# A change to a kernel

A Trainium2 kernel in Tile for eight cores. Each change is traced through the code before it is run; then its result is given, and at the end why.

## The inputs

From the reference program:

~~~python
kernel_name = 'mk_prb_d1_jaxref_r4_92c536'
~~~

The reference program's inputs, by name, type and shape, before any split over the cores:

~~~text
L0_attn_x: bfloat16 [4, 1024, 256]
L0_attn_W_qkv: bfloat16 [256, 768]
L0_attn_b_qkv: bfloat16 [768]
L0_attn_W_out: bfloat16 [256, 256]
L0_attn_b_out: bfloat16 [256]
L0_ffn_w_gate: bfloat16 [16, 256]
L0_ffn_w1_e: bfloat16 [16, 128, 256]
L0_ffn_w3_e: bfloat16 [16, 128, 256]
L0_ffn_w2_e: bfloat16 [16, 256, 128]
L0_ffn_w1_s: bfloat16 [256, 256]
L0_ffn_w3_s: bfloat16 [256, 256]
L0_ffn_w2_s: bfloat16 [256, 256]
~~~

## The kernel

This version passes the check below.

~~~python
import contextlib
import numpy as np
import ml_dtypes
import concourse.bass as bass
import concourse.tile as tile
from concourse import mybir
AF = mybir.ActivationFunctionType
OP = mybir.AluOpType
BF = mybir.dt.bfloat16
F32 = mybir.dt.float32
I32 = mybir.dt.int32
AX = mybir.AxisListType
ET = mybir.EngineType
C0 = 54.0
BMAX = 128.0
MMAX = 10.0
def input_shard_spec():
    return {"L0_attn_x": (("core_a", "core_b"), None, None)}
NCB = 128 + 4 * 128 + 8 + 64
def _tables():
    bf = ml_dtypes.bfloat16
    cb = np.zeros((128, NCB), np.float32)
    cb[:, :128] = np.eye(128)
    for gg in range(2):
        for j in range(4):
            for r in range(16):
                src = 16 * (4 * gg + j)
                cb[src + r, 128 + gg * 256 + 32 * j + r] = 1.0
                rot, sg = (r + 8, -1.0) if r < 8 else (r - 8, 1.0)
                cb[src + rot, 128 + gg * 256 + 128 + 32 * j + r] = sg
                cb[src + r, 640 + 4 * gg + j] = 1.0
                for hg in range(2):
                    g = 2 * hg + gg
                    cb[32 * j + r, 648 + g * 16 + 4 * g + j] = 1.0
    cf = np.zeros((128, 16), np.float32)
    for v in range(4):
        cf[32 * v : 32 * v + 32, v % 2] = 1.0
        cf[32 * v : 32 * v + 32, 2 + v % 2] = -1.0
        cf[32 * v + 16, 4] = -4.0 * C0
        cf[32 * v + 16, 5] = 1.0
    inv = 1.0 / 10000.0 ** (np.arange(0, 16, 2, dtype=np.float64) / 16)
    ang = np.arange(1024)[None, :] * inv[:, None]
    cos, sin = np.cos(ang), np.sin(ang)
    tb = np.zeros((128, 2, 1024), np.float32)
    for p in range(128):
        tb[p, 0] = cos[p % 8]
        tb[p, 1] = sin[p % 8]
    return cb.astype(bf), cf, tb.astype(bf)
def kernel(tc: tile.TileContext, ins: dict, outs: list) -> None:
    nc = tc.nc
    cb_np, cf_np, tb_np = _tables()
    cb_d = nc.inline_tensor(cb_np, name="cbt")
    cf_d = nc.inline_tensor(cf_np, name="cft")
    tb_d = nc.inline_tensor(tb_np, name="ropet")
    x2 = ins["L0_attn_x"][0]
    wqkv, bqkv = ins["L0_attn_W_qkv"], ins["L0_attn_b_qkv"]
    wout, bout = ins["L0_attn_W_out"], ins["L0_attn_b_out"]
    wg = ins["L0_ffn_w_gate"]
    w1e, w3e, w2e = ins["L0_ffn_w1_e"], ins["L0_ffn_w3_e"], ins["L0_ffn_w2_e"]
    w1s, w3s, w2s = ins["L0_ffn_w1_s"], ins["L0_ffn_w3_s"], ins["L0_ffn_w2_s"]
    out = outs[0]
    with contextlib.ExitStack() as es:
        cp = es.enter_context(tc.sbuf_pool(name="const", bufs=1))
        wk = es.enter_context(tc.sbuf_pool(name="work", bufs=3))
        pp = es.enter_context(tc.psum_pool(name="ps", bufs=2))
        dp = es.enter_context(tc.tile_pool(name="dram", bufs=1, space=bass.MemoryType.DRAM))
        BUFS = {"s": 2, "g": 1, "u": 1, "a0": 1, "a1": 1}
        def ps(shape, dtype, tag, name):
            return pp.tile(shape, dtype, tag=tag, bufs=BUFS[tag], name=name)
        xt = cp.tile([128, 8, 256], BF, name="xt")
        cb = cp.tile([128, NCB], BF, name="cb")
        brow = cp.tile([6, 128], BF, name="brow")
        cf = cp.tile([128, 16], F32, name="cf")
        wn = cp.tile([128, 2, 768], BF, name="wn")
        tb = cp.tile([128, 2, 1024], BF, name="tb")
        bor = cp.tile([1, 256], BF, name="bor")
        wo = cp.tile([128, 2, 256], BF, name="wo")
        w1T = cp.tile([128, 2, 18 * 128], BF, name="w1T")
        w3T = cp.tile([128, 2, 18 * 128], BF, name="w3T")
        wx = cp.tile([128, 2, 18 * 128], BF, name="wx")
        w2T = cp.tile([128, 18, 256], BF, name="w2T")
        wgT = cp.tile([128, 2, 16], BF, name="wgT")
        xrT = cp.tile([128, 2, 512], BF, name="xrT")
        tq = cp.tile([128, 2, 512], BF, name="tq")
        xo = cp.tile([128, 4, 256], BF, name="xo")
        ones = cp.tile([128, 128], BF, name="ones")
        warm = cp.tile([128, 1], F32, name="warm")
        epst = cp.tile([128, 1], F32, name="epst")
        zb = cp.tile([128, 512], BF, name="zb")
        w1f = w1e[:, :, :].rearrange("e f h -> (e f) h")
        w3f = w3e[:, :, :].rearrange("e f h -> (e f) h")
        w2f = w2e[:, :, :].rearrange("e h f -> (e h) f")
        with tc.manual_schedule(engines={ET.SP, ET.Activation, ET.Pool, ET.DVE}):
            for b in range(2):
                nc.scalar.dma_start(out=xt[:, 4 * b : 4 * b + 4, :], in_=x2[b * 512 : (b + 1) * 512, :].rearrange("(t p) c -> p t c", p=128))
            nc.gpsimd.dma_start(out=cb[:], in_=cb_d[:, :])
            nc.gpsimd.dma_start(out=brow[:], in_=bqkv[:].rearrange("(o n) -> o n", n=128))
            nc.scalar.dma_start(out=cf[:], in_=cf_d[:, :])
            nc.scalar.dma_start(out=wn[:], in_=wqkv[:, :].rearrange("(k p) n -> p k n", p=128))
            nc.scalar.dma_start(out=tb[:], in_=tb_d[:, :, :])
            nc.vector.memset(epst[:], 1e-5)
            nc.vector.memset(zb[:], 0.0)
            nc.vector.memset(ones[:], 1.0)
            nc.scalar.activation(out=warm[:], in_=epst[:], func=AF.Sqrt)
            pid = nc.partition_id()
            half = pid % 2
            own = half * 512
            nc.gpsimd.dma_start(out=tq[:], in_=tb_d[:, :, bass.ds(own, 512)])
            nc.gpsimd.dma_start(out=wo[:], in_=wout[:, :].rearrange("(k p) n -> p k n", p=128))
            nc.gpsimd.dma_start(out=bor[:], in_=bout[:].rearrange("(o n) -> o n", o=1))
            nc.gpsimd.dma_start(out=xo[:], in_=x2[bass.ds(own, 512), :].rearrange("(t p) c -> p t c", p=128))
            nc.sync.dma_start_transpose(out=xrT[:], in_=x2[bass.ds(own, 512), :])
            nc.sync.dma_start_transpose(out=wgT[:], in_=wg[:, :])
            nc.sync.dma_start_transpose(out=w1T[:, :, 2048:2304], in_=w1s[:, :])
            nc.sync.dma_start_transpose(out=w3T[:, :, 2048:2304], in_=w3s[:, :])
            nc.sync.dma_start_transpose(out=w2T[:, 16:18, :], in_=w2s[:, :])
            def swap(c0, c1):
                nc.sync.dma_start(out=wx[0:64, :, c0:c1], in_=w1T[64:128, :, c0:c1])
                nc.sync.dma_start(out=wx[64:128, :, c0:c1], in_=w3T[0:64, :, c0:c1])
            for q in range(4):
                nc.sync.dma_start_transpose(out=w1T[:, :, q * 512 : (q + 1) * 512], in_=w1f[q * 512 : (q + 1) * 512, :])
                nc.sync.dma_start_transpose(out=w3T[:, :, q * 512 : (q + 1) * 512], in_=w3f[q * 512 : (q + 1) * 512, :])
                if q == 0:
                    swap(2048, 2304)
                nc.sync.dma_start_transpose(
                    out=w2T[:, q * 4 : (q + 1) * 4, :].rearrange("p e h -> p (e h)").rearrange("p (o n) -> p o n", o=1),
                    in_=w2f[q * 1024 : (q + 1) * 1024, :],
                )
                if q > 0:
                    swap(q * 512 - 512, q * 512)
            swap(1536, 2048)
        ident = cb[:, 0:128]
        bm8 = cb[:, 640:648]
        def sel(gg, s):
            return cb[:, 128 + gg * 256 + s * 128 : 256 + gg * 256 + s * 128]
        acc = [ps([128, 512], F32, f"a{r}", f"acc{r}") for r in range(2)]
        for r in range(2):
            nc.tensor.matmul(acc[r][:], lhsT=zb[64 * r : 64 * r + 64, 0:128], rhs=zb[64 * r : 64 * r + 64, :], start=True, stop=True)
        mv = cp.tile([128, 8, 2], F32, name="mv")
        rstd = cp.tile([128, 8], F32, name="rstd")
        nmr = cp.tile([128, 8], F32, name="nmr")
        xn = cp.tile([128, 8, 256], BF, name="xn")
        xnT = cp.tile([128, 2, 1024], BF, name="xnT")
        bcol = cp.tile([128, 8], F32, name="bcol")
        with tc.manual_schedule(engines={ET.PE, ET.Activation, ET.DVE}):
            def warmup(k):
                for i in range(k):
                    nc.tensor.matmul(acc[i % 2][:], lhsT=zb[:, 0:128], rhs=zb[:], start=True, stop=True)
            warmup(28)
            pb = ps([128, 8], BF, "g", "pb")
            nc.tensor.transpose(pb[:, 0:6], brow[:], ident[0:6, 0:6])
            st = cp.tile([128, 8, 6], F32, name="st")
            def stats(i):
                nc.vector.bn_stats(out=st[:, i, :], in_=xt[:, i, :])
            def aggr(i):
                nc.vector.bn_aggr(out=mv[:, i, :], in_=st[:, i, :])
            def root(b):
                sl = slice(4 * b, 4 * b + 4)
                nc.scalar.activation(out=rstd[:, sl], in_=mv[:, sl, 1], func=AF.Sqrt, bias=epst[:])
            def norm(b):
                sl = slice(4 * b, 4 * b + 4)
                nc.vector.reciprocal(out=rstd[:, sl], in_=rstd[:, sl])
                nc.vector.scalar_tensor_tensor(out=nmr[:, sl], in0=mv[:, sl, 0], scalar=-1.0, in1=rstd[:, sl], op0=OP.mult, op1=OP.mult)
                for i in range(4 * b, 4 * b + 4):
                    nc.vector.tensor_scalar(
                        out=xn[:, i, :], in0=xt[:, i, :], scalar1=rstd[:, i : i + 1], scalar2=nmr[:, i : i + 1],
                        op0=OP.mult, op1=OP.add,
                    )
            def tpose(b):
                for k in range(2):
                    pt = ps([128, 512], BF, "gu"[k], "pt")
                    for i in range(4):
                        nc.tensor.transpose(pt[:, i * 128 : (i + 1) * 128], xn[:, 4 * b + i, k * 128 : (k + 1) * 128], ident)
                    if b == 1 and k == 0:
                        nc.vector.tensor_copy(out=xnT[:, k, b * 512 : (b + 1) * 512], in_=pt[:])
                    else:
                        nc.scalar.copy(out=xnT[:, k, b * 512 : (b + 1) * 512], in_=pt[:])
            stats(0)
            for i in range(1, 8):
                stats(i)
                aggr(i - 1)
                if i == 4:
                    root(0)
            aggr(7)
            root(1)
            nc.scalar.activation(out=warm[:], in_=rstd[:, 7:8], func=AF.Tanh)
            norm(0)
            tpose(0)
            warmup(4)
            norm(1)
            nc.vector.tensor_copy(out=bcol[:, 0:6], in_=pb[:, 0:6])
            tpose(1)
        xoT = cp.tile([128, 2, 512], BF, name="xoT")
        nc.vector.tensor_copy(out=xoT[:], in_=xnT[:, :, bass.ds(own, 512)])
        xs = cp.tile([128, 2, 512], BF, name="xs")
        nc.gpsimd.dma_start(out=xs[0:64], in_=xoT[64:128])
        nc.gpsimd.dma_start(out=xs[64:128], in_=xoT[0:64])
        Qz = cp.tile([128, 4, 2, 512], BF, name="Qz")
        Kf = cp.tile([128, 4, 1024], BF, name="Kf")
        sq = [cp.tile([128, 1536], BF, name=f"sq{h}") for h in range(2)]
        ksum = cp.tile([128, 4], F32, name="ksum")
        krs, qrs = {}, {}
        def prep_a(hg):
            kqb = wk.tile([128, 1536], BF, name="kqb", bufs=2)
            kb, qb = kqb[:, 512:1536], kqb[:, 0:512]
            kr = wk.tile([128, 2, 1024], BF, name="kr", bufs=2)
            pk = ps([128, 2, 512], F32, "s", "pk")
            for hf in range(2):
                hs = slice(hf * 512, (hf + 1) * 512)
                for k in range(2):
                    nc.tensor.matmul(pk[:, hf, :], lhsT=wn[:, k, 256 + hg * 128 : 384 + hg * 128], rhs=xnT[:, k, hs], start=(k == 0), stop=(k == 1))
                nc.scalar.activation(out=kb[:, hs], in_=pk[:, hf, :], func=AF.Identity, bias=bcol[:, 2 + hg : 3 + hg])
                nc.vector.tensor_tensor(out=kr[:, :, hs], in0=kb[:, hs].unsqueeze(1).to_broadcast([128, 2, 512]), in1=tb[:, :, hs], op=OP.mult)
            pq = ps([128, 512], F32, "g", "pq")
            for k in range(2):
                nc.tensor.matmul(pq[:], lhsT=wn[:, k, hg * 128 : (hg + 1) * 128], rhs=xoT[:, k, :], start=(k == 0), stop=(k == 1))
            nc.scalar.activation(out=qb, in_=pq[:], func=AF.Identity, bias=bcol[:, hg : hg + 1])
            qr = wk.tile([128, 2, 512], BF, name="qr", bufs=2)
            nc.vector.tensor_tensor(out=qr[:], in0=qb.unsqueeze(1).to_broadcast([128, 2, 512]), in1=tq[:], op=OP.mult)
            (nc.gpsimd if hg == 0 else nc.vector).tensor_tensor(out=sq[hg][:], in0=kqb[:], in1=kqb[:], op=OP.mult)
            krs[hg], qrs[hg] = kr, qr
        def prep_b(hg):
            kr, qr = krs[hg], qrs[hg]
            for gg in range(2):
                g = 2 * hg + gg
                pk2 = ps([128, 2, 512], F32, "s", "pk2")
                for hf in range(2):
                    hs = slice(hf * 512, (hf + 1) * 512)
                    for s in range(2):
                        nc.tensor.matmul(pk2[:, hf, :], lhsT=sel(gg, s), rhs=kr[:, s, hs], start=(s == 0), stop=(s == 1))
                nc.scalar.activation(out=Kf[:, g, :], in_=pk2[:].rearrange("p a b -> p (a b)"), func=AF.Identity, bias=cf[:, 5:6], accum_out=ksum[:, g : g + 1])
                pq2 = ps([128, 512], F32, "u", "pq2")
                for s in range(2):
                    nc.tensor.matmul(pq2[:], lhsT=sel(gg, s), rhs=qr[:, s, :], start=(s == 0), stop=(s == 1))
                Qf = wk.tile([128, 512], BF, name="Qf", bufs=2)
                nc.vector.tensor_scalar(out=Qf[:], in0=pq2[:], scalar1=cf[:, 4:5], scalar2=None, op0=OP.add)
                for jj in range(2):
                    nc.vector.tensor_scalar(out=Qz[:, g, jj, :], in0=Qf[:], scalar1=cf[:, jj : jj + 1], scalar2=None, op0=OP.mult)
        def guard():
            pn = ps([128, 12, 16], F32, "s", "pn")
            for hg in range(2):
                for i in range(12):
                    nc.tensor.matmul(pn[:, i, hg * 8 : hg * 8 + 8], lhsT=sq[hg][:, i * 128 : (i + 1) * 128], rhs=bm8, start=True, stop=True)
            mx = cp.tile([128, 2, 16], BF, name="mx")
            nc.vector.tensor_reduce(out=mx[:, 0, :], in_=pn[:, 0:4, :].rearrange("p t h -> p h t"), axis=AX.X, op=OP.max)
            nc.vector.tensor_reduce(out=mx[:, 1, :], in_=pn[:, 4:12, :].rearrange("p t h -> p h t"), axis=AX.X, op=OP.max)
            ks2 = cp.tile([128, 4], BF, name="ks2")
            kss = cp.tile([128, 4], F32, name="kss")
            nc.vector.tensor_scalar(out=kss[:], in0=ksum[:], scalar1=BMAX / MMAX / 1024.0, scalar2=None, op0=OP.mult)
            nc.vector.tensor_tensor(out=ks2[:], in0=kss[:], in1=kss[:], op=OP.mult)
            pnt = ps([16, 2, 128], BF, "s", "pnt")
            for s in range(2):
                nc.tensor.transpose(pnt[:, s, :], mx[:, s, :], ident)
            mq = cp.tile([16, 4], F32, name="mq")
            nc.vector.tensor_reduce(out=mq[:, 0:2], in_=pnt[:], axis=AX.X, op=OP.max)
            pkb = ps([16, 8], F32, "s", "pkb")
            for g in range(4):
                nc.tensor.matmul(pkb[:, 0:1], lhsT=cb[:, 648 + g * 16 : 664 + g * 16], rhs=ks2[:, g : g + 1], start=(g == 0), stop=(g == 3))
            nc.vector.tensor_tensor(out=mq[:, 2:3], in0=mq[:, 1:2], in1=pkb[:, 0:1], op=OP.max)
            nc.vector.tensor_tensor(out=mq[:, 3:4], in0=mq[:, 0:1], in1=mq[:, 2:3], op=OP.mult)
            fl = cp.tile([16, 1], BF, name="fl")
            nc.vector.tensor_scalar(out=fl[:], in0=mq[:, 3:4], scalar1=(4.0 * BMAX) ** 2, scalar2=None, op0=OP.is_lt)
            pf = ps([1, 8], F32, "s", "pf")
            nc.tensor.matmul(pf[:, 0:1], lhsT=fl[:], rhs=ones[0:16, 0:1], start=True, stop=True)
            fi = cp.tile([1, 1], I32, name="fi")
            nc.vector.tensor_copy(out=fi[:], in_=pf[:, 0:1])
            good = nc.values_load(fi[0:1, 0:1], engines=[ET.PE, ET.DVE], min_val=0, max_val=16)
            with tc.If(good < 16, preferred_fallthrough_block=False):
                true_max()
        def true_max():
            idf = wk.tile([128, 128], F32, name="idf", bufs=1)
            nc.vector.tensor_copy(out=idf[:], in_=ident)
            M = wk.tile([128, 4, 128], F32, name="M", bufs=1)
            nc.vector.memset(M[:], 0.0)
            for g in range(4):
                for j in range(4):
                    rs = slice(64 * (j // 2), 64 * (j // 2) + 64)
                    for qt in range(4):
                        sp = ps([128, 2, 512], F32, "s", "sp")
                        for hf in range(2):
                            nc.tensor.matmul(sp[:, hf, :], lhsT=Qz[rs, g, j % 2, qt * 128 : (qt + 1) * 128], rhs=Kf[rs, g, hf * 512 : (hf + 1) * 512], start=True, stop=True)
                        nc.vector.tensor_reduce(out=M[:, qt, 32 * j + 16 : 32 * j + 17], in_=sp[:].rearrange("p a b -> p (a b)"), axis=AX.X, op=OP.max)
                MT = ps([128, 512], F32, "g", "MT")
                for qt in range(4):
                    nc.tensor.transpose(MT[:, qt * 128 : (qt + 1) * 128], M[:, qt, :], idf[:])
                for jj in range(2):
                    nc.vector.scalar_tensor_tensor(out=Qz[:, g, jj, :], in0=MT[:], scalar=cf[:, 2 + jj : 3 + jj], in1=Qz[:, g, jj, :], op0=OP.mult, op1=OP.add)
        cbc = [cp.tile([128, 4, 2, 16, 32], BF, name=f"cbc{c}") for c in range(2)]
        def gate():
            pg = ps([128, 128], F32, "u", "pg")
            for i in range(4):
                for k in range(2):
                    nc.tensor.matmul(pg[:, i * 16 : (i + 1) * 16], lhsT=xrT[:, k, i * 128 : (i + 1) * 128], rhs=wgT[:, k, :], start=(k == 0), stop=(k == 1))
            for k in range(2):
                nc.tensor.matmul(pg[:, 64:80], lhsT=ones[:], rhs=wgT[:, k, :], start=(k == 0), stop=(k == 1))
            V, G = nc.vector, nc.gpsimd
            mo = cp.tile([128, 4, 2], F32, name="mo")
            nc.vector.tensor_copy(out=mo[:], in_=mv[:, bass.ds(half * 4, 4), :])
            ro = cp.tile([128, 4], F32, name="ro")
            nc.vector.tensor_copy(out=ro[:], in_=rstd[:, bass.ds(half * 4, 4)])
            pgs = cp.tile([128, 5, 16], F32, name="pgs")
            V.tensor_copy(out=pgs[:], in_=pg[:, 0:80].rearrange("p (t e) -> p t e", e=16))
            lg = cp.tile([128, 4, 16], F32, name="lg")
            G.tensor_tensor(out=lg[:], in0=pgs[:, 4:5, :].to_broadcast([128, 4, 16]), in1=mo[:, :, 0:1].to_broadcast([128, 4, 16]), op=OP.mult)
            G.tensor_tensor(out=lg[:], in0=pgs[:, 0:4, :], in1=lg[:], op=OP.subtract)
            G.tensor_tensor(out=lg[:], in0=lg[:], in1=ro[:].unsqueeze(2).to_broadcast([128, 4, 16]), op=OP.mult)
            nc.scalar.activation(out=lg[:], in_=lg[:], func=AF.Tanh, scale=0.5)
            sc = cp.tile([128, 4, 4, 4], F32, name="sc")
            scf = sc[:].rearrange("p t g e -> p (t g e)")
            G.tensor_scalar(out=scf, in0=lg[:].rearrange("p t e -> p (t e)"), scalar1=0.5, scalar2=0.5, op0=OP.mult, op1=OP.add)
            s2 = scf.rearrange("p (n a b) -> p n a b", a=2, b=2)
            hi = cp.tile([128, 16, 2], F32, name="hi")
            lo = cp.tile([128, 16, 2], F32, name="lo")
            V.tensor_tensor(out=hi[:], in0=s2[:, :, :, 0], in1=s2[:, :, :, 1], op=OP.max)
            V.tensor_tensor(out=lo[:], in0=s2[:, :, :, 0], in1=s2[:, :, :, 1], op=OP.min)
            V.tensor_tensor(out=lo[:], in0=hi[:], in1=lo[:], op=OP.add)
            gs = cp.tile([128, 4, 4], F32, name="gs")
            gsf = gs[:].rearrange("p t g -> p (t g)")
            gt1 = cp.tile([128, 16], F32, name="gt1")
            V.tensor_tensor(out=gt1[:], in0=lo[:, :, 0], in1=lo[:, :, 1], op=OP.max)
            V.tensor_tensor(out=gsf, in0=hi[:, :, 0], in1=hi[:, :, 1], op=OP.add)
            V.tensor_tensor(out=gsf, in0=gsf, in1=gt1[:], op=OP.max)
            rk = cp.tile([128, 4, 4], F32, name="rk")
            cmp_ = cp.tile([128, 4, 4], F32, name="cmp_")
            V.memset(rk[:], 0.0)
            for a in range(4):
                ga = gs[:, :, a : a + 1]
                if a > 0:
                    V.tensor_tensor(out=cmp_[:, :, 0:a], in0=ga.to_broadcast([128, 4, a]), in1=gs[:, :, 0:a], op=OP.is_gt)
                if a < 3:
                    V.tensor_tensor(out=cmp_[:, :, a + 1 : 4], in0=ga.to_broadcast([128, 4, 3 - a]), in1=gs[:, :, a + 1 : 4], op=OP.is_ge)
                V.memset(cmp_[:, :, a : a + 1], 0.0)
                V.tensor_tensor(out=rk[:], in0=rk[:], in1=cmp_[:], op=OP.add)
            al = cp.tile([128, 4, 4], F32, name="al")
            V.tensor_scalar(out=al[:], in0=rk[:], scalar1=1.5, scalar2=None, op0=OP.is_lt)
            mk = cp.tile([128, 4, 16], F32, name="mk")
            mk4 = mk[:].rearrange("p t (g e) -> p t g e", e=4)
            sp1 = cp.tile([128, 4, 4, 4], F32, name="sp1")
            G.tensor_scalar(out=sp1[:].rearrange("p t g e -> p (t g e)"), in0=scf, scalar1=1.0, scalar2=None, op0=OP.add)
            G.tensor_tensor(out=mk4, in0=sp1[:], in1=al[:].unsqueeze(3).to_broadcast([128, 4, 4, 4]), op=OP.mult)
            m8 = cp.tile([128, 4, 8], F32, name="m8")
            rep = cp.tile([128, 4, 16], F32, name="rep")
            for i in range(4):
                V.max(out=m8[:, i, :], in_=mk[:, i, :])
            V.memset(m8[:, :, 4:8], 0.0)
            for i in range(4):
                V.match_replace(out=rep[:, i, :], in_to_replace=m8[:, i, :], in_values=mk[:, i, :], imm_value=-2.0)
            cw = cp.tile([128, 4, 16], F32, name="cw")
            V.scalar_tensor_tensor(out=cw[:], in0=rep[:], scalar=-2.0, in1=sc[:].rearrange("p t g e -> p t (g e)"), op0=OP.is_equal, op1=OP.mult)
            cw4 = cw[:].rearrange("p t (g e) -> p t g e", e=4)
            V.tensor_tensor(out=cw4, in0=cw4, in1=al[:].unsqueeze(3).to_broadcast([128, 4, 4, 4]), op=OP.mult)
            ws = cp.tile([128, 4], F32, name="ws")
            V.tensor_reduce(out=ws[:], in_=cw[:], axis=AX.X, op=OP.add)
            V.tensor_scalar(out=ws[:], in0=ws[:], scalar1=1e-6, scalar2=2.0, op0=OP.add, op1=OP.mult)
            V.reciprocal(out=ws[:], in_=ws[:])
            cwb = cp.tile([128, 4, 16], BF, name="cwb")
            V.tensor_tensor(out=cwb[:], in0=cw[:], in1=ws[:].unsqueeze(2).to_broadcast([128, 4, 16]), op=OP.mult)
            cT = cp.tile([128, 2, 32], BF, name="cT")
            V.transpose(out=cT[:].rearrange("p c k -> p (c k)"), in_=cwb[:].rearrange("p t e -> p (t e)"))
            for c in range(2):
                cd = dp.tile([128, 32], BF, name=f"cd{c}")
                G.dma_start(out=cd[:], in_=cT[:, c, :])
                G.dma_start(
                    out=cbc[c][:].rearrange("p a t e k -> p (a t e k)"),
                    in_=cd[:].rearrange("r k -> (r k)").rearrange("(o n) -> o n", o=1).to_broadcast([128, 4096]),
                )
        Va = cp.tile([128, 8, 16, 17], BF, name="Va")
        nc.gpsimd.memset(Va[:, :, :, 16:17], 1.0)
        def vproj(tiles):
            for i in tiles:
                pv_ = ps([128, 256], F32, "gu"[i % 2], "pv_")
                for k in range(2):
                    nc.tensor.matmul(pv_[:], lhsT=xnT[:, k, i * 128 : (i + 1) * 128], rhs=wn[:, k, 512:768], start=(k == 0), stop=(k == 1))
                dst = Va[:, i, :, 0:16]
                src = pv_[:].rearrange("p (h d) -> p h d", d=16)
                nc.scalar.copy(out=dst, in_=src)
        xres = cp.tile([128, 4, 256], F32, name="xres")
        def residual():
            bvT = cp.tile([128, 2, 128], BF, name="bvT")
            for k in range(2):
                nc.vector.tensor_scalar(out=bvT[:, k, :], in0=ones[:], scalar1=bcol[:, 4 + k : 5 + k], scalar2=None, op0=OP.mult)
            pbo = ps([128, 256], F32, "u", "pbo")
            for k in range(2):
                nc.tensor.matmul(pbo[:], lhsT=bvT[:, k, :], rhs=wo[:, k, :], start=(k == 0), stop=False)
            nc.tensor.matmul(pbo[:], lhsT=ones[0:1, :], rhs=bor[0:1, :], start=False, stop=True)
            brd = cp.tile([128, 256], F32, name="brd")
            nc.scalar.copy(out=brd[:], in_=pbo[:])
            for i in range(4):
                nc.gpsimd.tensor_tensor(out=xres[:, i, :], in0=xo[:, i, :], in1=brd[:], op=OP.add)
        def gu_mm(gp, up, e, a, ts):
            for kk in range(4):
                for r, dst in ((0, gp), (1, up)):
                    src, w = (xoT, (w1T, w3T)[r]) if kk % 2 == r else (xs, wx)
                    rs = slice(64 * r, 64 * r + 64)
                    nc.tensor.matmul(dst[:, a, :], lhsT=w[rs, kk // 2, e * 128 : (e + 1) * 128], rhs=src[rs, kk // 2, ts], start=(kk == 0), stop=(kk == 3))
        def silu_u(gp, up, out_, shape, comb):
            t = wk.tile(shape, BF, name="t")
            nc.scalar.activation(out=t[:], in_=gp[:], func=AF.Tanh, scale=0.5)
            uc = wk.tile(shape, BF, name="uc")
            if comb is None:
                nc.vector.tensor_scalar(out=uc[:], in0=up[:], scalar1=0.5, scalar2=None, op0=OP.mult)
            else:
                nc.vector.tensor_tensor(
                    out=uc[:].rearrange("p e (a k) -> p a e k", k=32), in0=up[:].rearrange("p e (a k) -> p a e k", k=32), in1=comb, op=OP.mult
                )
            av = wk.tile(shape, BF, name="av")
            nc.vector.scalar_tensor_tensor(out=av[:], in0=t[:], scalar=1.0, in1=gp[:], op0=OP.add, op1=OP.mult)
            nc.gpsimd.tensor_tensor(out=out_, in0=av[:], in1=uc[:], op=OP.mult)
        def y_mm(h, a, ts, e):
            for r in range(2):
                rs = slice(64 * r, 64 * r + 64)
                nc.tensor.matmul(acc[r][:, 0:256], lhsT=h[rs, a, ts], rhs=w2T[rs, e, :], start=False, stop=True, skip_group_check=True)
        hsh = [cp.tile([128, 2, 256], BF, name=f"hsh{c}") for c in range(2)]
        class Shared:
            def __init__(self, c):
                self.c = c
            def first(self):
                self.gp = ps([128, 2, 256], F32, "g", "gps")
                self.up = ps([128, 2, 256], F32, "u", "ups")
                gu_mm(self.gp, self.up, 16, 0, slice(self.c * 256, (self.c + 1) * 256))
            def second(self):
                gu_mm(self.gp, self.up, 17, 1, slice(self.c * 256, (self.c + 1) * 256))
                silu_u(self.gp, self.up, hsh[self.c][:], [128, 2, 256], None)
            def third(self):
                pass
        class Group:
            def __init__(self, n):
                self.t, self.q = n // 4, n % 4
                self.ts = slice(self.t * 128, self.t * 128 + 128)
            def first(self):
                self.gp = ps([128, 4, 128], F32, "g", "gp")
                self.up = ps([128, 4, 128], F32, "u", "up")
                for a in range(2):
                    gu_mm(self.gp, self.up, 4 * self.q + a, a, self.ts)
            def second(self):
                for a in range(2, 4):
                    gu_mm(self.gp, self.up, 4 * self.q + a, a, self.ts)
                self.h = wk.tile([128, 4, 128], BF, name="h")
                silu_u(self.gp, self.up, self.h[:], [128, 4, 128], cbc[self.t // 2][:, :, self.t % 2, 4 * self.q : 4 * self.q + 4, :])
            def third(self):
                if self.q == 0:
                    for a in range(2):
                        y_mm(hsh[self.t // 2], a, slice((self.t % 2) * 128, (self.t % 2) * 128 + 128), 16 + a)
                for a in range(4):
                    y_mm(self.h, a, slice(0, 128), 4 * self.q + a)
                if self.q == 3:
                    yx = xres[:, self.t, :]
                    nc.vector.tensor_tensor(out=yx, in0=acc[0][:, 0:256], in1=yx, op=OP.add)
                    nc.vector.tensor_tensor(out=yx, in0=acc[1][:, 0:256], in1=yx, op=OP.add)
                    if self.t < 3:
                        for r in range(2):
                            nc.vector.memset(acc[r][:, 0:256], 0.0)
        mine = [cp.tile([128, 2, 256], BF, name=f"mine{c}") for c in range(2)]
        every = [cp.tile([128, 8, 512], BF, name=f"every{c}") for c in range(2)]
        on = [cp.tile([128, 2, 256], BF, name=f"on{c}") for c in range(2)]
        its = [(c, g, kt) for c in range(2) for g in range(4) for kt in range(8)]
        ptile = {}
        def scores(n):
            c, g, kt = its[n]
            s = ps([128, 2, 512], F32, "s", "s")
            for r in range(2):
                rs = slice(64 * r, 64 * r + 64)
                nc.tensor.matmul(s[:, r, :], lhsT=Kf[rs, g, kt * 128 : (kt + 1) * 128], rhs=Qz[rs, g, :, c * 256 : (c + 1) * 256], start=True, stop=True)
            return s
        def exps(n, s):
            p = wk.tile([128, 4, 256], BF, name="p", bufs=6)
            nc.scalar.activation(out=p[:].rearrange("p j q -> p (j q)"), in_=s[:].rearrange("p a b -> p (a b)"), func=AF.Exp, scale=0.25)
            ptile[n] = p
        def pvs(n):
            c, g, kt = its[n]
            p = ptile.pop(n)
            for j in range(4):
                for q in range(2):
                    o = 256 + (j * 2 + q) * 17
                    for r in range(2):
                        rs = slice(64 * r, 64 * r + 64)
                        nc.tensor.matmul(acc[r][:, o : o + 17], lhsT=p[rs, j, q * 128 : (q + 1) * 128], rhs=Va[rs, kt, 4 * g + j, :], start=False, stop=True, skip_group_check=True)
            if kt == 7:
                pa = wk.tile([128, 4, 2, 17], F32, name="pa")
                paf = pa[:].rearrange("p j q d -> p (j q d)")
                nc.vector.tensor_copy(out=paf, in_=acc[0][:, 256:392])
                if n < 63:
                    nc.vector.memset(acc[0][:, 256:392], 0.0)
                nc.vector.tensor_tensor(out=paf, in0=acc[1][:, 256:392], in1=paf, op=OP.add)
                if n < 63:
                    nc.vector.memset(acc[1][:, 256:392], 0.0)
                rl = wk.tile([128, 4, 2], F32, name="rl")
                nc.vector.reciprocal(out=rl[:], in_=pa[:, :, :, 16])
                for q in range(2):
                    nc.vector.tensor_tensor(
                        out=on[c][:, q, g * 64 : (g + 1) * 64].rearrange("p (j d) -> p j d", d=16), in0=pa[:, :, q, 0:16],
                        in1=rl[:, :, q : q + 1].to_broadcast([128, 4, 16]), op=OP.mult,
                    )
        def outproj(c):
            pt2 = ps([128, 2, 2, 128], BF, "u", "pt2")
            for q in range(2):
                for k in range(2):
                    nc.tensor.transpose(pt2[:, q, k, :], on[c][:, q, k * 128 : (k + 1) * 128], ident)
            oT = wk.tile([128, 2, 2, 128], BF, name="oT", bufs=1)
            nc.vector.tensor_copy(out=oT[:], in_=pt2[:])
            po = ps([128, 2, 256], F32, "g", "po")
            for q in range(2):
                for k in range(2):
                    nc.tensor.matmul(po[:, q, :], lhsT=oT[:, q, k, :], rhs=wo[:, k, :], start=(k == 0), stop=(k == 1))
            nc.vector.tensor_tensor(out=mine[c][:], in0=po[:], in1=xres[:, 2 * c : 2 * c + 2, :], op=OP.add)
        def send(c):
            with tc.collective(replica_groups=[list(range(8))], shared_outs=[every[c][:]], sems=1) as cc:
                (recv,) = cc.sems
                inc = cc.remote_dma_broadcast_einops(every[c][:], mine[c][:].rearrange("p q f -> p (q f)"), remote_sem=recv, repeat="R p f -> S p R f")
                cc.wait_inc(recv, inc, acquire=[every[c][:]])
            ov = out[:, :, :].rearrange("b t f -> (b t) f").rearrange("(r c q p) f -> c p r q f", r=8, c=2, q=2)
            for q in range(2):
                nc.sync.dma_start(out=ov[c][:, :, q, :], in_=every[c][:, :, q * 256 : (q + 1) * 256])
        with tc.manual_schedule(engines={ET.PE}):
            prep_a(0)
            gate()
            prep_a(1)
            warmup(3)
            prep_b(0)
            residual()
            vproj(range(0, 2))
            prep_b(1)
            vproj(range(2, 8))
        guard()
        groups = [Shared(0)] + [Group(n) for n in range(8)] + [Shared(1)] + [Group(n) for n in range(8, 16)]
        at = {}
        for m, gr in enumerate(groups):
            s0 = int(m * 3.3)
            at.setdefault(s0, []).append(gr.first)
            at.setdefault(s0 + 1, []).append(gr.second)
            s2 = s0 + 6
            if s2 % 8 == 1:
                s2 += 1
            at.setdefault(s2, []).append(gr.third)
            if m in (2, 11):
                at[s2].append(lambda c=m // 9, gr=gr: nc.gpsimd.tensor_copy(out=every[c][:, 0, 0:4], in_=gr.h[:, 0, 0:4]))
        with tc.manual_schedule(engines={ET.PE, ET.Activation}):
            exps(0, scores(0))
            for n in range(66):
                if n + 1 < 64:
                    sn = scores(n + 1)
                late = n % 8 < 2
                if 1 <= n <= 64 and not late:
                    pvs(n - 1)
                for f in at.get(n, ()):
                    f()
                if n + 1 < 64:
                    exps(n + 1, sn)
                if 1 <= n <= 64 and late:
                    pvs(n - 1)
                if n == 37:
                    outproj(0)
                    send(0)
            outproj(1)
            send(1)
~~~

## The check

Each version is built for the chip and then run in the instruction-level simulator with its race detector on. The run must end, and the outputs must be finite and agree with the reference within bounds. A version can fail by a data race, a semaphore race, a deadlock, NaN or inf, wrong values, a read of memory that it has not written, or a refusal by the build. The simulator fills memory that was never written with NaN and refuses most reads of bytes that still belong to an earlier tile. Tile gives a tile its slot at its first write; tiles of one tag take their slots in the order in which the code first writes them, while other ready work may be reordered; a deadlock over slots is found when the kernel is built.

## Change 1, to the kernel above

~~~diff
--- before.py
+++ after.py
@@ -406,10 +406,13 @@
             av = wk.tile(shape, BF, name="av")
             nc.vector.scalar_tensor_tensor(out=av[:], in0=t[:], scalar=1.0, in1=gp[:], op0=OP.add, op1=OP.mult)
             nc.gpsimd.tensor_tensor(out=out_, in0=av[:], in1=uc[:], op=OP.mult)
+        fresh = [True, True]
+        ytile = [None]
         def y_mm(h, a, ts, e):
             for r in range(2):
                 rs = slice(64 * r, 64 * r + 64)
-                nc.tensor.matmul(acc[r][:, 0:256], lhsT=h[rs, a, ts], rhs=w2T[rs, e, :], start=False, stop=True, skip_group_check=True)
+                nc.tensor.matmul(acc[r][:, 0:256], lhsT=h[rs, a, ts], rhs=w2T[rs, e, :], start=fresh[r], stop=True, skip_group_check=True)
+                fresh[r] = False
         hsh = [cp.tile([128, 2, 256], BF, name=f"hsh{c}") for c in range(2)]
         class Shared:
             def __init__(self, c):
@@ -435,21 +438,16 @@
             def second(self):
                 for a in range(2, 4):
                     gu_mm(self.gp, self.up, 4 * self.q + a, a, self.ts)
-                self.h = wk.tile([128, 4, 128], BF, name="h")
+                self.h = wk.tile([128, 4, 128], BF, name="h", bufs=5)
                 silu_u(self.gp, self.up, self.h[:], [128, 4, 128], cbc[self.t // 2][:, :, self.t % 2, 4 * self.q : 4 * self.q + 4, :])
             def third(self):
+                assert ytile[0] in (None, self.t)
+                ytile[0] = self.t
                 if self.q == 0:
                     for a in range(2):
                         y_mm(hsh[self.t // 2], a, slice((self.t % 2) * 128, (self.t % 2) * 128 + 128), 16 + a)
                 for a in range(4):
                     y_mm(self.h, a, slice(0, 128), 4 * self.q + a)
-                if self.q == 3:
-                    yx = xres[:, self.t, :]
-                    nc.vector.tensor_tensor(out=yx, in0=acc[0][:, 0:256], in1=yx, op=OP.add)
-                    nc.vector.tensor_tensor(out=yx, in0=acc[1][:, 0:256], in1=yx, op=OP.add)
-                    if self.t < 3:
-                        for r in range(2):
-                            nc.vector.memset(acc[r][:, 0:256], 0.0)
         mine = [cp.tile([128, 2, 256], BF, name=f"mine{c}") for c in range(2)]
         every = [cp.tile([128, 8, 512], BF, name=f"every{c}") for c in range(2)]
         on = [cp.tile([128, 2, 256], BF, name=f"on{c}") for c in range(2)]
@@ -474,23 +472,26 @@
                     o = 256 + (j * 2 + q) * 17
                     for r in range(2):
                         rs = slice(64 * r, 64 * r + 64)
-                        nc.tensor.matmul(acc[r][:, o : o + 17], lhsT=p[rs, j, q * 128 : (q + 1) * 128], rhs=Va[rs, kt, 4 * g + j, :], start=False, stop=True, skip_group_check=True)
+                        nc.tensor.matmul(acc[r][:, o : o + 17], lhsT=p[rs, j, q * 128 : (q + 1) * 128], rhs=Va[rs, kt, 4 * g + j, :], start=fresh[r], stop=True, skip_group_check=True)
+                        fresh[r] = False
             if kt == 7:
-                pa = wk.tile([128, 4, 2, 17], F32, name="pa")
-                paf = pa[:].rearrange("p j q d -> p (j q d)")
-                nc.vector.tensor_copy(out=paf, in_=acc[0][:, 256:392])
-                if n < 63:
-                    nc.vector.memset(acc[0][:, 256:392], 0.0)
-                nc.vector.tensor_tensor(out=paf, in0=acc[1][:, 256:392], in1=paf, op=OP.add)
-                if n < 63:
-                    nc.vector.memset(acc[1][:, 256:392], 0.0)
+                pa = wk.tile([128, 392], F32, name="pa", bufs=2)
+                lo = 0 if ytile[0] is not None else 256
+                nc.vector.tensor_copy(out=pa[:, lo:], in_=acc[0][:, lo:392])
+                nc.vector.tensor_tensor(out=pa[:, lo:], in0=acc[1][:, lo:392], in1=pa[:, lo:], op=OP.add)
+                po_ = pa[:, 256:392].rearrange("p (j q d) -> p j q d", j=4, q=2)
                 rl = wk.tile([128, 4, 2], F32, name="rl")
-                nc.vector.reciprocal(out=rl[:], in_=pa[:, :, :, 16])
+                nc.vector.reciprocal(out=rl[:], in_=po_[:, :, :, 16])
                 for q in range(2):
                     nc.vector.tensor_tensor(
-                        out=on[c][:, q, g * 64 : (g + 1) * 64].rearrange("p (j d) -> p j d", d=16), in0=pa[:, :, q, 0:16],
+                        out=on[c][:, q, g * 64 : (g + 1) * 64].rearrange("p (j d) -> p j d", d=16), in0=po_[:, :, q, 0:16],
                         in1=rl[:, :, q : q + 1].to_broadcast([128, 4, 16]), op=OP.mult,
                     )
+                if ytile[0] is not None:
+                    yx = xres[:, ytile[0], :]
+                    nc.gpsimd.tensor_tensor(out=yx, in0=pa[:, 0:256], in1=yx, op=OP.add)
+                fresh[:] = [True, True]
+                ytile[0] = None
         def outproj(c):
             pt2 = ps([128, 2, 2, 128], BF, "u", "pt2")
             for q in range(2):
@@ -524,31 +525,35 @@
         guard()
         groups = [Shared(0)] + [Group(n) for n in range(8)] + [Shared(1)] + [Group(n) for n in range(8, 16)]
         at = {}
+        ready = [0, 10, 12, 15, 19, 26, 27, 29, 32, 0, 39, 42, 45, 48, 52, 55, 58, 62]
         for m, gr in enumerate(groups):
             s0 = int(m * 3.3)
-            at.setdefault(s0, []).append(gr.first)
-            at.setdefault(s0 + 1, []).append(gr.second)
-            s2 = s0 + 6
-            if s2 % 8 == 1:
-                s2 += 1
-            at.setdefault(s2, []).append(gr.third)
+            at.setdefault(s0, []).append((gr.first, False))
+            at.setdefault(s0 + 1, []).append((gr.second, True))
+            at.setdefault(ready[m], []).append((gr.third, False))
             if m in (2, 11):
-                at[s2].append(lambda c=m // 9, gr=gr: nc.gpsimd.tensor_copy(out=every[c][:, 0, 0:4], in_=gr.h[:, 0, 0:4]))
+                f = lambda c=m // 9, gr=gr: nc.gpsimd.tensor_copy(out=every[c][:, 0, 0:4], in_=gr.h[:, 0, 0:4])
+                at[ready[m]].append((f, False))
         with tc.manual_schedule(engines={ET.PE, ET.Activation}):
             exps(0, scores(0))
-            for n in range(66):
+            for n in range(65):
                 if n + 1 < 64:
                     sn = scores(n + 1)
+                fs = at.get(n, [])
                 late = n % 8 < 2
-                if 1 <= n <= 64 and not late:
+                for f, early in fs:
+                    if early:
+                        f()
+                if n >= 1 and not late:
                     pvs(n - 1)
-                for f in at.get(n, ()):
-                    f()
+                for f, early in fs:
+                    if not early:
+                        f()
                 if n + 1 < 64:
                     exps(n + 1, sn)
-                if 1 <= n <= 64 and late:
+                if n >= 1 and late:
                     pvs(n - 1)
-                if n == 37:
+                if n == 35:
                     outproj(0)
                     send(0)
             outproj(1)
~~~

### Trace

1. The hunks in diff order.
 - `y_mm`: `start=False` becomes `start=fresh[r]`, per `acc` bank; new lists `fresh`, `ytile`.
 - `Group.second`: tag `h` goes from 3 to 5 slots.
 - `Group.third`: adds an assert on `ytile`; the per-tile drain to `xres` and the zero memsets of columns 0:256 go.
 - `pvs`: `start=fresh[r]`; `pa` becomes [128, 392] F32 with 2 slots; one drain covers `lo:392`; the memsets of 256:392 go; GpSimd adds into `xres`; flags reset.
 - The schedule: `ready` table, early/late split, loop of 65 trips, `outproj(0)`/`send(0)` at n = 35.

2. Accumulation without memsets. Each `acc[r]` is [128, 512] F32, one 2 KiB bank. In trip 9, `pvs(8)` opens with j=0, q=0, o=256, `start=True` for r=0 and r=1, then both flags are False. Does that one start cover columns 273:392 and 0:256? By the Trainium skill's PSUM page, a first matmul clears the bits of the whole bank on the quadrants it writes; the output has 128 partitions, so all four. The next seven (j, q) pairs meet clear bits and overwrite, and kt=1..7 add. The first `y_mm` of the window overwrites 0:256 and later ones add. No stale partial sum survives.

3. Could a start fall in mid-window and wipe a live sum? `fresh[:] = [True, True]` is set only at kt==7, after the drain lines. PE is under `manual_schedule`, so matmuls keep code order, and that page has them completing in program order. One start per bank per window follows.

4. Window boundaries by hand. `pvs(n-1)` has kt==7 at n = 8, 16, ..., 64; there n % 8 == 0, so `late` holds and the thirds of that trip run before the drain. Windows are thus trips 1-8, 9-16, 17-24, 25-32, 33-40, 41-48, 49-56, 57-64.
 Thirds: m=1,2,3 (t=0) at 10, 12, 15 in the second window; m=4 (t=0) at 19 in the third; m=5..8 (t=1) at 26, 27, 29, 32 in the fourth; m=10 (t=2) at 39 in the fifth; m=11..13 (t=2) at 42, 45, 48 in the sixth; m=14,15 (t=3) at 52, 55; m=16,17 (t=3) at 58, 62.
 No window mixes two t, so `assert ytile[0] in (None, self.t)` holds. Tiles 0, 2 and 3 span two windows, and each drain adds its part into `xres`, which totals correctly.

5. Are unwritten columns drained? In window one `ytile[0]` is None, so `lo = 256` and `pa[:, 256:]` alone is written and read. Every later window has at least one third, and each writes all of 0:256. The eight 17-column blocks fill 256:392. The view `(j q d)` with j=4, q=2 gives d=17, which matches `o = 256 + (j * 2 + q) * 17`.

6. Removed memsets also ordered DVE before PE. What now holds PE back in trip 9? The start matmul writes `acc[0][:, 256:273]`, which the DVE copy of `acc[0][:, lo:392]` reads, so Tile draws the WAR edge; likewise r=1 against the add that reads `acc[1]`. Every later matmul to these banks stands behind those on the PE queue. No third runs at n % 8 == 1, so `pvs` always opens the window. The two row tiles still write separate banks.

7. Thirds against their producers. Seconds run at int(3.3m)+1: m=1 at 4, m=2 at 7, m=3 at 10, m=4 at 14, m=5 at 17, m=6 at 20, m=7 at 24, m=8 at 27, m=10 at 34, m=17 at 57; each precedes its third. `hsh[1]` is produced at trip 30, first used at 39. `Shared.third` is `pass`, so the zeros in `ready` are harmless.

8. Slots of `h`. At trip 10 m=1,2,3 are live; at trip 24 m=5,6,7; at trip 27 the second of m=8 comes early while m=6,7 are live. Three of five slots suffice. The extra `every` copies read `h` at 12 and 42, right after their thirds, before `send(0)` at 35 and `send(1)` at the end.

9. Tags `g` and `u`, one slot each. First trips are 0, 3, 6, 9, 13, 16, 19, 23, 26, 29, 33, 36, ...; seconds are one later; the sets never meet. `outproj(0)` at 35 falls after the second at 34 and before the first at 36, so no tile is held open across it. Moving `second` ahead of `pvs(n-1)` adds no wait: it needs only its own `gp`, `up` and resident weights.

10. Does `outproj(0)` at 35 see finished data? `on[0]` gets its last piece from `pvs(31)` in trip 32, and `xres` tiles 0 and 1 get their last adds at drains 24 and 32, all traced earlier, so Tile orders GpSimd's write before DVE's read. `outproj(1)` follows trip 64, which runs `pvs(63)`; `range(65)` drops only an empty trip, since the last scheduled entry is 62.

11. Operands and space. The DVE add has one PSUM input, and the GpSimd add has `pa` and `xres`, both SBUF F32. `h` grows by 2 x 1024 B and `pa` from 3 x 544 to 2 x 1568 B, about 3.5 KB together. Rough total: const about 147 KB, work about 54 KB, near 201,000 B against about 212,992 B usable, a margin above 5 KiB.

12. Two slots of `pa`: a drain needs the GpSimd add of two windows back, which waits on nothing newer, so no slot cycle forms. In the remote exchange only the point of issue moves; wait and acquire lines are untouched.

13. Weighing. No fault was met. The riskiest new access is the accumulation of `y_mm` with `start=False` onto bits cleared by a start at columns 256:273. It is closed by the whole-bank clear and by `fresh[:] = [True, True]` occurring once per drain. The forecast is that the version passes.

Verdict before the run: it passes the check (chance of passing: 88 in 100).

### Result

The version passed the check.

## Why change 1 passed

A near version deadlocked:

~~~text
concourse.bass_interp.DeadlockException: Deadlock detected!
Tile pt2_2196 (needed by I-2197, InstMatmult from kernel.py::499) is waiting for a slot of tag 'u' of pool 'ps' (bufs=1); all of that tag's slots are held by up_2177.
If the tiles on a line above must be live at the same time, raise bufs= for their tag or give some of them another tag.
Core 0, ins I-2198, InstMatmult from kernel.py::499 deadlocked waiting for instruction I-2197, InstMatmult from kernel.py::499 to start in instruction I-2198
Core 0, ins I-2199, InstMatmult from kernel.py::499 deadlocked waiting for instruction I-2198, InstMatmult from kernel.py::499 to start in instruction I-2199
[cut]
~~~

From that version to this one:

~~~diff
--- before.py
+++ after.py
@@ -554,5 +554,5 @@
                 if n >= 1 and late:
                     pvs(n - 1)
-                if n == 36:
+                if n == 35:
                     outproj(0)
                     send(0)
~~~

The tightest place is where `outproj(0)` falls among the groups. Tag `u` has one slot (`"u": 1`), and `outproj` takes it for `pt2`. A group's `up` takes it in `first`, at `int(m * 3.3)`, and gives it back only after `silu_u`, called in `second` one trip later. PE is under `manual_schedule`, so its code order stands.

With `if n == 35` the slot is not held by an unfinished group: m=10 has `first` at 33 and `second` at 34, and m=11 has `first` at 36.

The near version has `if n == 36`. There `first` of m=11 runs earlier in the same trip, so its `up` holds the slot (`up_2177`; the message names no group, but every earlier group has its `second` ahead of this point on PE). The transposes into `pt2` wait for it, while the `second` matmuls of trip 37, whose results let `silu_u` finish and free it, stand behind them on PE. That closes the cycle: "Tile pt2_2196 ... is waiting for a slot of tag 'u'". That a deadlock over slots is found when the kernel is built is stated under the check, not by the message.

In the kernel before the change, `n == 37` was safe because `second` of m=11 ran earlier in that trip.

The merged window holds because a start clears the whole bank's bits on the written quadrants (skill page), and `fresh` is reset once per drain.

On a chip. No chip run of this version is shown, and a pass in the simulator leaves that open.

The trace in hindsight. The forecast was right. Step 9 decided it: `outproj(0)` at 35 lies between the `second` at 34 and the `first` at 36, just what the near version's run bears out. One side remark there is false: `second` "needs only its own `gp`, `up` and resident weights". It also reads `xoT` and `xs`, reads `cbc` for a `Group`, and takes slots of `t`, `uc`, `av` and, for a `Group`, `h`. The three live `h` tiles of step 8 fit in five slots. The windows, `ready` trips and space totals recount correctly. The pass settles for the simulator the doubts about bank clears, the ordering of drains and PE, and slots.

To carry over. When a block that takes a one-slot PSUM tag is moved within a hand-ordered PE stream, list the first and last trip of every other holder of that tag and place the block where no holder still needs PE work queued behind it.
